# A change to a kernel

A Trainium2 kernel in Tile for eight cores. Each change is traced through the code before it is run; then its result is given, and at the end why.

## The inputs

From the reference program:

~~~python
kernel_name = 'mk_sandwich_d1_jaxref_r4_f4a655'
~~~

The reference program's inputs, by name, type and shape, before any split over the cores:

~~~text
L0_attn_x: bfloat16 [4, 1024, 256]
L0_attn_norm_w: bfloat16 [256]
L0_attn_in_proj_w: bfloat16 [256, 1024]
L0_attn_conv_w: bfloat16 [512, 1, 4]
L0_attn_dt_w: bfloat16 [512, 512]
L0_attn_dt_b: bfloat16 [512]
L0_attn_A_log: bfloat16 [512, 16]
L0_attn_B_w: bfloat16 [512, 16]
L0_attn_C_w: bfloat16 [512, 16]
L0_attn_D_skip: bfloat16 [512]
L0_attn_out_proj_w: bfloat16 [512, 256]
L0_ffn_gate_w: bfloat16 [256, 8]
L0_ffn_Wg: bfloat16 [8, 256, 704]
L0_ffn_Wu: bfloat16 [8, 256, 704]
L0_ffn_Wd: bfloat16 [8, 704, 256]
L0_ffn_Sg: bfloat16 [256, 352]
L0_ffn_Su: bfloat16 [256, 352]
L0_ffn_Sd: bfloat16 [352, 256]
~~~

## The kernel

This version passes the check below. Parts that the changes do not touch are left out, as marked.

~~~python
import contextlib
import concourse.bass as bass
import concourse.tile as tile
from concourse import mybir
from concourse.libnrt import (
    PhysicalAddress,
    TRN2_NUM_CORES_PER_NODE,
    get_dma_mask_from_physical,
    logical_to_physical_core_id,
)
from concourse.kernels.custom_comms.operand import DstId, remote_transfer
from concourse.masks import make_identity, make_upper_triangular
F32, F16, BF = mybir.dt.float32, mybir.dt.float16, mybir.dt.bfloat16
ACT = mybir.ActivationFunctionType
OP = mybir.AluOpType
GROUPS = [list(range(8))]
ET = mybir.EngineType
T, D, DI, NS, NE, IM, ISH = 1024, 256, 512, 16, 8, 704, 352
TM = 256
NCH = 4
HC = 128
CAP = 192
NOSLOT = 1000.0
IF = 640
IT = IM - IF
def input_shard_spec():
    return {
        "L0_attn_x": (("core_a", "core_b"), None, None),
        "L0_attn_dt_w": (None, "hbm"),
        "L0_attn_dt_b": ("hbm",),
        "L0_attn_A_log": ("hbm", None),
        "L0_attn_D_skip": ("hbm",),
    }
def core_at(arm, rank):
    base = arm.logical - arm.logical % 8
    return logical_to_physical_core_id((base + rank) % TRN2_NUM_CORES_PER_NODE, arm.node_id_4, trn_type="TRN2")
def kernel(tc, ins, outs):
    nc = tc.nc
    V, S, G, P, Y = nc.vector, nc.scalar, nc.gpsimd, nc.tensor, nc.sync
    I = {k.replace("L0_attn_", "").replace("L0_ffn_", ""): v for k, v in ins.items()}
# ... lines 41 to 46 left out
    with es:
# ... lines 48 to 51 left out
        dr = es.enter_context(tc.tile_pool(name="dr", bufs=1, space=bass.MemoryType.DRAM))
        pre_stack = contextlib.ExitStack()
        pre = pre_stack.enter_context(tc.sbuf_pool(name="pre", bufs=1))
        xin = pre.tile([128, 8, D], BF, name="xin")
        xsrc = I["x"][0, :, :].rearrange("(n p) d -> p n d", p=128)
        win = pre.tile([128, 2, 1024], BF, name="win")
        wsrc = I["in_proj_w"][:, :].rearrange("(k p) m -> p k m", p=128)
        cw = pre.tile([128, 4, 4], BF, name="cw")
        csrc = I["conv_w"][:, 0, :]
        wdt = pre.tile([128, 4, 256], BF, name="wdt")
        wbc = pre.tile([128, 4, 32], BF, name="wbc")
        wob = pre.tile([128, 4, 256], BF, name="wob")
        wo = cst.tile([128, 4, 256], F16, name="wo")
        alog = pre.tile([128, 2, 16], BF, name="alog")
        S.dma_start(out=xin[:, 0:4, :], in_=xsrc[:, 0:4, :])
        S.dma_start(out=alog[:], in_=I["A_log"][:, :].rearrange("(k p) s -> p k s", p=128))
        HALF = ((0, own), (1, oth))
# ... lines 69 to 72 left out
        nw = pre.tile([128, 2], BF, name="nw")
        S.dma_start(out=nw[:], in_=I["norm_w"][:].rearrange("(k p) -> p k", p=128))
        S.dma_start(out=xin[:, 4:8, :], in_=xsrc[:, 4:8, :])
# ... lines 76 to 80 left out
        dtb = pre.tile([1, 256], BF, name="dtb")
        Y.dma_start(out=dtb[:], in_=I["dt_b"][:].rearrange("(o f) -> o f", o=1))
        dsk = pre.tile([128, 2], BF, name="dsk")
        Y.dma_start(out=dsk[:], in_=I["D_skip"][:].rearrange("(k p) -> p k", p=128))
        ident = cst.tile([128, 128], F16, name="ident")
        make_identity(nc, ident[:])
        nhalf = cst.tile([128, 8], F32, name="nhalf")
        G.memset(nhalf[:], -0.5)
        cwf = pre.tile([128, 4, 4], F32, name="cwf")
        cdg = pre.tile([128, 4, 4, 128], F16, name="cdg")
        dskf = pre.tile([128, 2], F32, name="dskf")
        ddg = pre.tile([128, 2, 128], F16, name="ddg")
        nwf = pre.tile([128, 2], F32, name="nwf")
        Aexp = pre.tile([128, 2, 16], F16, name="Aexp")
        adg = pre.tile([128, 2, NS, 128], F16, name="adg")
        wgs = big.tile([128, NE - 1, 2, IF], BF, name="wg")
        wus = big.tile([128, NE - 1, 2, IF], BF, name="wu")
        gu = big.tile([128, NE, 2, 2 * IT], BF, name="gu")
        wg = [wgs[:, e] for e in range(NE - 1)]
        wu = [wus[:, e] for e in range(NE - 1)]
        sg = big.tile([128, 2, ISH], BF, name="sg")
        su = big.tile([128, 2, ISH], BF, name="su")
        sd = big.tile([128, 3, 256], BF, name="sd")
        gw = cst.tile([128, 2, 8], BF, name="gw")
        xo = cst.tile([128, NCH, D], BF, name="xo")
        def load_expert(e):
            for q, (w, n) in enumerate(((wg, "Wg"), (wu, "Wu"))):
                src = I[n][e].rearrange("(k p) i -> p k i", p=128)
                Y.dma_start(out=w[e], in_=src[:, :, 0:IF])
                Y.dma_start(out=gu[:, e, :, q * IT:(q + 1) * IT], in_=src[:, :, IF:IM])
        def load_weights(part):
            if part == 0:
                for j, o in HALF:
                    Y.dma_start(out=wob[:, 2 * j:2 * j + 2, :], in_=I["out_proj_w"][bass.ds(o, 256), :].rearrange("(k p) c -> p k c", p=128))
                Y.dma_start(out=gw[:], in_=I["gate_w"][:, :].rearrange("(k p) e -> p k e", p=128))
                Y.dma_start(out=xo[:], in_=I["x"][0, :, :].rearrange("(c hf p) d -> hf p c d", hf=2, p=128)[bass.ds(hh, 1), :, :, :].rearrange("o p c d -> (o p) c d"))
                Y.dma_start(out=sg[:, :, 0:ISH], in_=I["Sg"][:, :].rearrange("(k p) i -> p k i", p=128))
                Y.dma_start(out=su[:, :, 0:ISH], in_=I["Su"][:, :].rearrange("(k p) i -> p k i", p=128))
                Y.dma_start(out=sd[:, 0:2, :], in_=I["Sd"][0:256, :].rearrange("(k p) d -> p k d", p=128))
                Y.dma_start(out=sd[0:96, 2, :], in_=I["Sd"][256:352, :])
            for e in range(2 * part, min(2 * part + 2, NE - 1)):
                load_expert(e)
        ybuf = big.tile([128, 2, NCH, 2, HC], F16, name="ybuf")
        yrecv = big.tile([128, NCH, 2, HC], F16, name="yrecv")
        yown = big.tile([128, NCH, 2, HC], F16, name="yown")
        zT = big.tile([128, 2, 512], F16, name="zT")
        x1 = big.tile([128, NCH, D], F32, name="x1")
        zt = big.tile([128, NCH, D], F16, name="zt")
        mask = big.tile([128, NCH, 8], F16, name="mask")
        comb = big.tile([128, NCH, 8], F16, name="comb")
        posm = big.tile([128, NCH, 8], F16, name="posm")
        flag = big.tile([128, 1], mybir.dt.int32, name="flag")
        iota = cst.tile([128, CAP], F16, name="iota")
        G.iota(iota[:], pattern=[[1, CAP]], base=0, channel_multiplier=0, allow_small_or_imprecise_dtypes=True)
        upper = cst.tile([128, 128], F16, name="upper")
        make_upper_triangular(nc, upper[:], diag=False)
        ones = cst.tile([128, 128], F16, name="ones")
        G.memset(ones[:], 1.0)
        fin = big.tile([128, NCH, D], BF, name="fin")
        hv = V.snap(V.partition_id() % 2)
        def rstd_of(var_ap, eps, n, tag, mul=1.0):
            r = st.tile([128, n], F32, name=tag + str(n))
            V.tensor_scalar(out=r[:], in0=var_ap, scalar1=mul, scalar2=eps, op0=OP.mult, op1=OP.add)
            G.tensor_tensor(out=r[:], in0=r[:], in1=nhalf[:, 0:n], op=OP.pow)
            return r
        eps5 = cst.tile([128, 1], F32, name="eps5")
        G.memset(eps5[:], 1e-5)
        eps11 = cst.tile([128, 1], F32, name="eps11")
        G.memset(eps11[:], 1e-11)
        def rstd_act(var_ap, eps, n, tag, mul=1.0):
            r = st.tile([128, n], F32, name=tag + str(n))
            S.activation(out=r[:], in_=var_ap, func=ACT.Ln, scale=mul, bias=eps[:, 0:1])
            S.activation(out=r[:], in_=r[:], func=ACT.Exp, scale=-0.5)
            return r
        def stats(srcs, tag):
            n = len(srcs)
            mv = st.tile([128, n, 2], F32, name=f"mv{tag}{n}")
            s6 = st.tile([128, n, 6], F32, name=f"s6{tag}{n}")
            for i, s in enumerate(srcs):
                V.bn_stats(out=s6[:, i, :], in_=s)
            for i in range(n):
                V.bn_aggr(out=mv[:, i, :], in_=s6[:, i, :])
            return mv
        def neg_mean_r(mv, r, n, tag):
            m = st.tile([128, n], F32, name=f"nm{tag}{n}")
            V.scalar_tensor_tensor(out=m[:], in0=mv[:, :, 0], scalar=-1.0, in1=r[:], op0=OP.mult, op1=OP.mult)
            return m
        def pair_exchange(c0, c1, name):
            dst = yrecv[:, c0:c1].rearrange("p c j t -> p (c j t)")
            with tc.collective(replica_groups=GROUPS, shared_outs=[dst], sems=1, stream=name) as tcc:
                for arm in tc.SwitchCoreId([ET.Pool], n=4 * TRN2_NUM_CORES_PER_NODE):
                    rank = arm.logical % 8
                    ph = core_at(arm, rank ^ 1)
                    pa = PhysicalAddress.from_phys(ph)
                    mask = get_dma_mask_from_physical(arm.pa.phys, ph)
                    src = ybuf[:, (rank ^ 1) % 2, c0:c1].rearrange("p c j t -> p (c j t)")
                    tcc.remote_dma_fused([remote_transfer(dst_ids=[DstId(rid=pa.rid, pnc=pa.pnc)], dma_engine_mask=mask,
                                                          remote_sem=tcc.sems[0].sem, src=src, dst=dst)])
                    tcc.wait_inc(tcc.sems[0], bin(mask).count("1"), acquire=[dst])
            w = (c1 - c0) * 256
            V.tensor_copy(out=yown[:, c0:c1].rearrange("p c j t -> p (c j t)"),
                          in_=ybuf[:].rearrange("p q c j t -> p (q c j t)")[:, bass.ds(hv * 1024 + c0 * 256, w)])
# ... lines 183 to 185 left out
        py = scan_psum.enter_context(tc.psum_pool(name="py", bufs=1))
        def gate1(cs):
            ps = []
            for i, c in enumerate(cs):
                ptile = pt.tile([128, D], F32, name="ptr")
                for k in range(4):
                    src = yown if k < 2 else yrecv
                    P.matmul(ptile[:], lhsT=src[:, c, k % 2, :], rhs=wo[:, k, :], start=(k == 0), stop=(k == 3))
                ps.append(ptile)
            return ps
        def gate1s(cs, ps):
            mv = stats([p[:] for p in ps], "o")
            return rstd_act(mv[:, :, 1], eps5, len(cs), "ro")
        def gate1x(cs, ps, r):
            for i, c in enumerate(cs):
                V.scalar_tensor_tensor(out=x1[:, c, :], in0=ps[i][:], scalar=r[:, i:i + 1], in1=xo[:, c, :], op0=OP.mult, op1=OP.add)
        def gate1b(cs):
            mv = stats([x1[:, c, :] for c in cs], "z")
            return mv, rstd_act(mv[:, :, 1], eps5, len(cs), "rz")
        def normed(cs, mv, r):
            if len(cs) > 1:
                nm = neg_mean_r(mv, r, len(cs), "z")
            for i, c in enumerate(cs):
                if len(cs) > 1:
                    S.activation(out=zt[:, c, :], in_=x1[:, c, :], func=ACT.Identity, scale=r[:, i:i + 1], bias=nm[:, i:i + 1])
                else:
                    V.tensor_scalar(out=zt[:, c, :], in0=x1[:, c, :], scalar1=mv[:, i, 0:1], scalar2=r[:, i:i + 1], op0=OP.subtract, op1=OP.mult)
        def logits():
            pl = pm.tile([128, NCH, 8], F32, name="px")
            pzs = [(pt if c < 2 else py).tile([128, 2, 128], F16, name="ptr" if c < 2 else f"py{c % 2}") for c in range(NCH)]
# ... lines 216 to 218 left out
            for c in range(NCH):
                if c < NCH - 1:
                    S.activation(out=zT[:, :, c * 128:(c + 1) * 128], in_=pzs[c][:], func=ACT.Copy)
                else:
                    V.tensor_copy(out=zT[:, :, c * 128:(c + 1) * 128], in_=pzs[c][:])
                for k in range(2):
                    P.matmul(pl[:, c, :], lhsT=zT[:, k, c * 128:(c + 1) * 128], rhs=gw[:, k, :], start=(k == 0), stop=(k == 1))
            return pl
        def top2(pl):
            m8 = st.tile([128, NCH, 8], F32, name="m8")
# ... lines 229 to 231 left out
            lg = st.tile([128, NCH, 8], F32, name="lg")
            V.tensor_tensor(out=lg[:], in0=pl[:], in1=m8[:, :, 0:1].broadcast_to([128, NCH, 8]), op=OP.subtract)
            pp = pm.tile([128, NCH, 8], F32, name="pg")
            for c in range(NCH):
                P.matmul(pp[:, c, :], lhsT=upper[:], rhs=mask[:, c, :], start=True, stop=(c == 0))
                for q in range(c):
                    P.matmul(pp[:, c, :], lhsT=ones[:], rhs=mask[:, q, :], start=False, stop=(q == c - 1))
            S.activation(out=lg[:], in_=lg[:], func=ACT.Exp)
            m2 = st.tile([128, NCH, 8], F32, name="m2")
            V.tensor_scalar(out=m2[:], in0=mask[:], scalar1=-NOSLOT, scalar2=NOSLOT, op0=OP.mult, op1=OP.add)
            V.tensor_tensor(out=posm[:], in0=pp[:], in1=m2[:], op=OP.add)
            return lg
        def shares(lg):
            V.tensor_tensor(out=lg[:], in0=lg[:], in1=mask[:], op=OP.mult)
            den = st.tile([128, NCH, 1], F32, name="den")
            V.tensor_reduce(out=den[:], in_=lg[:], axis=mybir.AxisListType.X, op=OP.add)
            V.reciprocal(out=den[:], in_=den[:])
            V.tensor_tensor(out=comb[:], in0=lg[:], in1=den[:].broadcast_to([128, NCH, 8]), op=OP.mult)
        def overflow_flag():
            pn = pm.tile([128, 8], F32, name="pg")
            for q in range(NCH):
                P.matmul(pn[:], lhsT=ones[:], rhs=mask[:, q, :], start=(q == 0), stop=(q == NCH - 1))
            mx = st.tile([128, 1], F32, name="mx")
            V.tensor_reduce(out=mx[:], in_=pn[:], axis=mybir.AxisListType.X, op=OP.max)
            V.tensor_scalar(out=flag[:], in0=mx[:], scalar1=CAP + 0.5, scalar2=None, op0=OP.is_gt)
        with tc.sbuf_pool(name="ph", bufs=1) as ph, tc.sbuf_pool(name="wk1", bufs=2) as wk, tc.sbuf_pool(name="w3", bufs=3) as w3, tc.sbuf_pool(name="wb", bufs=1) as wb:
            xnT = ph.tile([128, 2, T], F16, name="xnT")
            xi = ph.tile([128, 4, 4 + T], F16, name="xi")
            V.memset(xi[:, :, 0:4], 0.0)
            xc = ph.tile([128, 4, NCH, TM], F16, name="xc")
            dts = ph.tile([128, 2, NCH, 3, HC], F16, name="dts")
            us = ph.tile([128, 2, NCH, 2, HC], F16, name="us")
            ucb = {}
            ones16 = ph.tile([16, 128], F32, name="ones16")
            V.memset(ones16[:], 1.0)
            ones1 = ph.tile([1, TM], BF, name="ones1")
            V.memset(ones1[:], 1.0)
            bcd = dr.tile([NCH, 32, TM], F16, name="bcd")
            bbs, cbs, abs_, bus, hls = {}, {}, {}, {}, {}
            def norm_tiles(lo, hi, act):
                mv = stats([xin[:, t, :] for t in range(lo, hi)], f"p{lo}")
                if act:
                    r2 = rstd_act(mv[:, :, 1], eps11, hi - lo, f"rp{lo}", mul=1.0 + 1e-6)
                else:
                    r2 = rstd_of(mv[:, :, 1], 1e-11, hi - lo, f"rp{lo}", mul=1.0 + 1e-6)
                return mv, r2
            def xn_part(lo, base, mv, r2):
                ptr = pt.tile([128, 2, 256], F16, name="ptr")
                for t in range(lo, lo + 2):
                    xn = wk.tile([128, D], F16, name="xn")
                    V.tensor_scalar(out=xn[:], in0=xin[:, t, :], scalar1=mv[:, t - base, 0:1], scalar2=r2[:, t - base:t - base + 1], op0=OP.subtract, op1=OP.mult)
                    for k in range(2):
                        P.transpose(ptr[:, k, (t - lo) * 128:(t - lo + 1) * 128], xn[:, k * 128:(k + 1) * 128], ident[:])
                return lo, ptr
            def xn_copy(part, eng):
                lo, ptr = part
                for k in range(2):
                    dst = xnT[:, k, lo * 128:lo * 128 + 256]
                    if eng is S:
                        S.activation(out=dst, in_=ptr[:, k, :], func=ACT.Copy, scale=nwf[:, k:k + 1])
                    else:
                        V.tensor_scalar(out=dst, in0=ptr[:, k, :], scalar1=nwf[:, k:k + 1], scalar2=None, op0=OP.mult)
            def gate(j, t0, n, name, dst):
                pg = (pt if name == "ptr" else pm).tile([128, n], F32, name=name)
                for k in range(2):
                    P.matmul(pg[:], lhsT=win[:, k, 512 + j * 128:512 + (j + 1) * 128], rhs=xnT[:, k, t0:t0 + n], start=(k == 0), stop=(k == 1))
                S.activation(out=dst, in_=pg[:], func=ACT.Silu)
            def inner(j, t0, n, name, src):
                px = pm.tile([128, n], F32, name=name)
                for k in range(2):
                    P.matmul(px[:], lhsT=win[:, k, j * 128:(j + 1) * 128], rhs=xnT[:, k, t0:t0 + n], start=(k == 0), stop=(k == 1))
                V.tensor_tensor(out=xi[:, j, 4 + t0:4 + t0 + n], in0=src, in1=px[:], op=OP.mult)
            def conv(c, j, name):
                t0 = c * TM
                pc = pm.tile([128, TM], F32, name=name)
                for k in range(4):
                    P.matmul(pc[:], lhsT=cdg[:, j, k, :], rhs=xi[:, j, t0 + 1 + k:t0 + 1 + k + TM], start=(k == 0), stop=(k == 3))
                S.activation(out=xc[:, j, c, :].rearrange("p (r k) -> p r k", r=2), in_=pc[:].rearrange("p (k r) -> p r k", r=2), func=ACT.Copy)
            prs, pcs = {}, {}
            def bcproj(c, names):
                pb = pm.tile([32, TM], F32, name=names[0])
                for k in range(4):
                    P.matmul(pb[:], lhsT=wbc[:, k, :], rhs=xc[:, k, c, :], start=(k == 0), stop=(k == 3))
                bc = wk.tile([32, TM], F16, name="bc")
                S.activation(out=bc[:], in_=pb[:], func=ACT.Copy)
                Y.dma_start(out=bcd[c], in_=bc[:])
                pc = pm.tile([16, HC], F32, name=names[1])
                for k in range(4):
                    P.matmul(pc[:], lhsT=wbc[:, k, 16:32], rhs=xc[:, k, c, 0:HC], start=(k == 0), stop=(k == 3))
                ce = wk.tile([16, HC], F32, name="ce")
                S.activation(out=ce[:], in_=pc[:], func=ACT.Copy)
                prs[c] = bc, ce
            def bcast(c):
                bbs[c] = wb.tile([128, NS, TM], F16, name="bb")
                cbs[c] = wk.tile([128, NS, TM], F16, name="cb")
                step = 8 if c == 0 else 16
                for s0 in range(0, 16, step):
                    Y.dma_start(out=bbs[c][:, s0:s0 + step, :], in_=bcd[c, s0:s0 + step, :].partition_broadcast(128))
                Y.dma_start(out=cbs[c][:], in_=bcd[c, 16:32, :].partition_broadcast(128))
            pds = {}
            def dt_mm(c, j, name):
                pd = pm.tile([128, TM], F32, name=name)
                for k in range(4):
                    P.matmul(pd[:], lhsT=wdt[:, k, j * 128:(j + 1) * 128], rhs=xc[:, k, c, :], start=(k == 0), stop=False)
                P.matmul(pd[:], lhsT=dtb[0:1, j * 128:(j + 1) * 128], rhs=ones1[:], start=False, stop=True)
                sp = wk.tile([128, TM], F32, name="sp")
                pds[c, j] = pd, sp
                S.activation(out=sp[:], in_=pd[:], func=ACT.Abs)
            def dt_log(c, j):
                pd, sp = pds[c, j]
                S.activation(out=sp[:], in_=sp[:], func=ACT.Exp, scale=-1.0)
                S.activation(out=sp[:], in_=sp[:], func=ACT.Ln, bias=1.0)
            def dt_max(c, j):
                pd, sp = pds[c, j]
                V.scalar_tensor_tensor(out=dts[:, j, c, 0:2, :].rearrange("p r k -> p (r k)"), in0=pd[:], scalar=0.0, in1=sp[:], op0=OP.max, op1=OP.add)
                V.tensor_tensor(out=dts[:, j, c, 2, :], in0=dts[:, j, c, 0, :], in1=dts[:, j, c, 1, :], op=OP.add)
            def u_mul(c, j):
                V.tensor_tensor(out=us[:, j, c].rearrange("p r k -> p (r k)"), in0=dts[:, j, c, 0:2, :].rearrange("p r k -> p (r k)"), in1=xc[:, j, c, :], op=OP.mult)
            def cb_pr(c):
                bc, ce = prs[c]
                prs[c] = wk.tile([16, HC], F32, name="pr")
                V.tensor_tensor(out=prs[c][:], in0=bc[0:16, 0:HC], in1=ce[:], op=OP.mult)
            def cb_mm(c, name):
                pcb = pm.tile([128, HC], F32, name=name)
                P.matmul(pcb[:], lhsT=ones16[:], rhs=prs[c][:], start=True, stop=True)
                prs[c] = pcb
            def cb_mul(c):
                ucb[c] = wk.tile([128, 2, HC], F16, name="ucb")
                V.tensor_tensor(out=ucb[c][:], in0=us[:, :, c, 0, :], in1=prs[c][:].unsqueeze(1).broadcast_to([128, 2, HC]), op=OP.mult)
            def exps(u, s0, s1):
                i, j = u // 2, u % 2
                if s0 == 0:
                    abs_[u] = w3.tile([128, 3, NS, HC], F16, name="ab")
                for s in range(s0, s1):
                    pe = pt.tile([128, 3, HC], F32, name="ptr")
                    P.matmul(pe[:].rearrange("p r k -> p (r k)"), lhsT=adg[:, j, s, :], rhs=dts[:, j, i].rearrange("p r k -> p (r k)"), start=True, stop=True)
                    S.activation(out=abs_[u][:, :, s, :], in_=pe[:], func=ACT.Exp, scale=-1.0)
            def bmul(u, s0=0, s1=NS):
                i, j = u // 2, u % 2
                if s0 == 0:
                    bus[u] = wb.tile([128, 2, NS, HC], F16, name="bu")
                for r in range(2):
                    V.tensor_tensor(out=bus[u][:, r, s0:s1, :], in0=us[:, j, i, r, :].unsqueeze(1).broadcast_to([128, s1 - s0, HC]), in1=bbs[i][:, s0:s1, r * HC:(r + 1) * HC], op=OP.mult)
            def tmul(u, s0=0, s1=NS):
                V.tensor_tensor(out=bus[u][:, 0, s0:s1, :], in0=bus[u][:, 0, s0:s1, :], in1=abs_[u][:, 1, s0:s1, :], op=OP.mult)
            def first(u, s0=0, s1=NS):
                if u >= 2:
                    if s0 == 0:
                        hls[u, "p"] = wk.tile([128, NS, 1], F16, name="hp")
                    V.tensor_tensor(out=hls[u, "p"][:, s0:s1, :], in0=abs_[u][:, 2, s0:s1, 0:1], in1=hls[u - 2][:, s0:s1, :], op=OP.mult)
                V.memset(abs_[u][:, 2, s0:s1, 0:1], 0.0)
            pbs = {}
            def bb(u, q):
                px = pm.tile([128, 4, HC], F32, name="px")
                pf = px[:].rearrange("p s k -> p (s k)")
                ss = slice(4 * q, 4 * q + 4)
                P.matmul(pf, lhsT=ident[:], rhs=bus[u][:, 1, ss, :].rearrange("p s k -> p (s k)"), start=True, stop=False)
                if u >= 2:
                    P.matmul(px[:, :, 0:1], lhsT=ident[:], rhs=hls[u, "p"][:, ss, :], start=False, stop=False)
                P.matmul(pf, lhsT=ident[:], rhs=bus[u][:, 0, ss, :].rearrange("p s k -> p (s k)"), start=False, stop=True)
                pbs[u, q] = pf
            def scan(u, q):
                ap = abs_[u][:, 2, 4 * q:4 * q + 4, :].rearrange("p s k -> p (s k)")
                V.tensor_tensor_scan(out=ap, data0=ap, data1=pbs[u, q], initial=0.0, op0=OP.mult, op1=OP.add)
                if q == 3 and u < 2 * NCH - 2:
                    hls[u] = wk.tile([128, NS, 1], F16, name=f"hl{u % 2}")
                    V.tensor_copy(out=hls[u][:], in_=abs_[u][:, 2, :, HC - 1:HC])
            def gmul(u, eng, s0=0, s1=NS):
                eng.tensor_tensor(out=abs_[u][:, 0, s0:s1, :], in0=abs_[u][:, 0, s0:s1, :], in1=cbs[u // 2][:, s0:s1, 0:HC], op=OP.mult)
            def ceven(u, eng, s0=0, s1=NS):
                a = abs_[u]
                if u < 2:
                    eng.memset(a[:, 0, s0:s1, 0:1], 0.0)
                else:
                    eng.tensor_tensor(out=a[:, 0, s0:s1, 0:1], in0=a[:, 0, s0:s1, 0:1], in1=hls[u - 2][:, s0:s1, :], op=OP.mult)
                eng.tensor_tensor(out=a[:, 0, s0:s1, 1:HC], in0=a[:, 0, s0:s1, 1:HC], in1=a[:, 2, s0:s1, 0:HC - 1], op=OP.mult)
            def codd(u, s0=0, s1=NS):
                V.tensor_tensor(out=abs_[u][:, 1, s0:s1, :], in0=abs_[u][:, 2, s0:s1, :], in1=cbs[u // 2][:, s0:s1, HC:TM], op=OP.mult)
            def ysum_parts(u):
                c, j = u // 2, u % 2
                pyt = []
                def head():
                    pyt.append(py.tile([128, TM], F32, name="py0"))
                    P.matmul(pyt[0][:], lhsT=ddg[:, j, :], rhs=xc[:, j, c, :], start=True, stop=False)
                    P.matmul(pyt[0][:, 0:HC], lhsT=ident[:], rhs=ucb[c][:, j, :], start=False, stop=False)
                def part(s0):
                    for s in range(s0, s0 + 4):
                        P.matmul(pyt[0][:].rearrange("p (r k) -> p r k", r=2), lhsT=ident[:], rhs=abs_[u][:, 0:2, s, :], start=False, stop=(s == NS - 1))
                def tail():
                    for q in range(2):
                        S.activation(out=ybuf[:, q, c, j, :].rearrange("p (k r) -> p r k", r=2), in_=pyt[0][:].rearrange("p (r q k) -> p q r k", r=2, q=2)[:, q], func=ACT.Copy)
                return [head] + [lambda s0=s0: part(s0) for s0 in range(0, NS, 4)] + [tail]
            def run(steps):
                for f in steps:
                    f()
            def weave(u, others, begin=0, per=1):
                k = 0
                for s in range(begin, NS):
                    exps(u, s, s + 1)
                    if s > begin + 1:
                        for f in others[k:k + per]:
                            f()
                        k += per
                run(others[k:])
            for q in range(14):
                warm = pm.tile([128, 512], F32, name="px")
                P.matmul(warm[:], lhsT=ident[:], rhs=ident[:].unsqueeze(1).broadcast_to([128, 4, 128]), start=True, stop=True)
            NLE = "natural_log_exp_and_others"
            S.preload_act_table_set(NLE)
            S.activation(out=Aexp[:], in_=alog[:], func=ACT.Exp)
            mv0, r0 = norm_tiles(0, 4, True)
            junk = st.tile([128, 8], F32, name="junk")
            S.activation(out=junk[:], in_=nhalf[:], func=ACT.Silu)
            V.tensor_copy(out=nwf[:], in_=nw[:])
            def junk_mm(n):
                for q in range(n):
                    warm = pm.tile([128, 512], F32, name="px")
                    P.matmul(warm[:], lhsT=ident[:], rhs=ident[:].unsqueeze(1).broadcast_to([128, 4, 128]), start=True, stop=True)
            sA = zt
            sB = [zT[:, 0, :], zT[:, 1, :]] + [yown[:].rearrange("p c j t -> p (c j t)")[:, q * 512:(q + 1) * 512] for q in range(2)]
# ... lines 452 to 455 left out
            for j in range(4):
                if j < 2:
                    for k in range(4):
                        V.tensor_scalar(out=cdg[:, j, k, :], in0=ident[:], scalar1=cwf[:, j, k:k + 1], scalar2=None, op0=OP.mult)
                else:
                    G.tensor_tensor(out=cdg[:, j], in0=ident[:].unsqueeze(1).broadcast_to([128, 4, 128]), in1=cwf[:, j, :].unsqueeze(2).broadcast_to([128, 4, 128]), op=OP.mult)
            xn_copy(xp, V)
            sgs = [wk.tile([128, TM], F16, name=f"sg{j % 2}") for j in range(4)]
            for j in range(4):
                gate(j, 0, TM, "pg", sgs[j][:])
                inner(j, 0, TM, "px", sgs[j][:])
            for j in range(4):
                gate(j, 256, 256, "ptr", sA[:, j, :])
            mv1, r1 = norm_tiles(4, 8, False)
            for j in range(2):
                for q in range(2):
                    G.tensor_tensor(out=adg[:, j, q * 8:q * 8 + 8], in0=ident[:].unsqueeze(1).broadcast_to([128, 8, 128]),
                                    in1=Aexp[:, j, q * 8:q * 8 + 8].unsqueeze(2).broadcast_to([128, 8, 128]), op=OP.mult)
            for j in range(4):
                conv(0, j, "px" if j % 2 else "pg")
            bcproj(0, ("pg", "px"))
            bcast(0)
            S.preload_act_table_set(NLE)
            xp = xn_part(4, 4, mv1, r1)
            dt_mm(0, 0, "pg")
            dt_log(0, 0)
            dt_mm(0, 1, "px")
            xn_copy(xp, V)
            xp = xn_part(6, 4, mv1, r1)
            dt_max(0, 0)
            u_mul(0, 0)
            cb_pr(0)
            xn_copy(xp, V)
            load_weights(0)
            load_weights(1)
            exps(0, 0, 3)
            dt_log(0, 1)
            for j in range(4):
                inner(j, 256, 256, "pg", sA[:, j, :])
            cb_mm(0, "pg")
            def chain(q):
                bmul(0, 4 * q, 4 * q + 4)
                tmul(0, 4 * q, 4 * q + 4)
                first(0, 4 * q, 4 * q + 4)
            def cd_steps(c):
                steps = [lambda j=j: conv(c, j, "pg") for j in range(4)]
                steps += [lambda: dt_mm(c, 0, "pg"), lambda: dt_mm(c, 1, "pg")]
                return steps + [lambda: dt_log(c, 0), lambda: dt_log(c, 1), lambda: (bcproj(c, ("px", "px")), bcast(c))]
            def cd_end(c):
                for j in range(2):
                    dt_max(c, j)
                for j in range(2):
                    u_mul(c, j)
            def mix(a, b):
                for k in range(max(len(a), len(b))):
                    run(a[k:k + 1] + b[k:k + 1])
            def decays(u, s0, s1):
                return [lambda s=s: exps(u, s, s + 1) for s in range(s0, s1)]
            def decays(u, s0, s1):
                return [lambda s=s: exps(u, s, s + 1) for s in range(s0, s1)]
            def nxt(u):
                bmul(u)
                tmul(u)
                first(u)
                gmul(u, G)
            exps(0, 3, 16)
            chain(0)
            chain(1)
            bb(0, 0)
            bb(0, 1)
            dt_max(0, 1)
            chain(2)
            scan(0, 0)
            exps(1, 0, 3)
            bb(0, 2)
            chain(3)
            scan(0, 1)
            exps(1, 3, 6)
            bb(0, 3)
            gmul(0, G)
            scan(0, 2)
            scan(0, 3)
            u_mul(0, 1)
            cb_mul(0)
            ceven(0, G)
            exps(1, 6, 16)
            cd = cd_steps(1)
            run(cd[:6])
            bmul(1)
            codd(0)
            tmul(1)
            first(1)
            gmul(1, G)
            gb = lambda j, h: gate(j, 512 + h * 256, 256, "ptr", sB[j][:, h * 256:(h + 1) * 256])
            xb = lambda j, h: inner(j, 512 + h * 256, 256, "pg", sB[j][:, h * 256:(h + 1) * 256])
            bb(1, 0)
            bb(1, 1)
            run(cd[6:])
            scan(1, 0)
            cd_end(1)
            cb_pr(1)
            exps(2, 0, 3)
            bb(1, 2)
            scan(1, 1)
            exps(2, 3, 6)
            cb_mm(1, "pg")
            bb(1, 3)
            scan(1, 2)
            V.tensor_copy(out=dskf[:], in_=dsk[:])
            for j in range(2):
                V.tensor_scalar(out=ddg[:, j, :], in0=ident[:], scalar1=dskf[:, j:j + 1], scalar2=None, op0=OP.mult)
            cb_mul(1)
            scan(1, 3)
            ceven(1, G)
            codd(1)
            mix(decays(2, 6, 16), ysum_parts(0))
            for q in range(3):
                gb(q, 0)
            nxt(2)
            bb(2, 0)
            bb(2, 1)
            scan(2, 0)
            gb(3, 0)
            for j in range(4):
                gb(j, 1)
            S.preload_act_table_set(NLE)
            bb(2, 2)
            scan(2, 1)
            xb(0, 0)
            xb(1, 0)
            exps(3, 0, 5)
            bb(2, 3)
            scan(2, 2)
            xb(2, 0)
            xb(3, 0)
            exps(3, 5, 7)
            scan(2, 3)
            ceven(2, G)
            codd(2)
            cd = cd_steps(2)
            ys = ysum_parts(1)
            mix(decays(3, 7, 16), ys[:2] + cd[:4] + ys[2:])
            run(cd[4:6])
            nxt(3)
            wsum = pre.tile([128, 4], F32, name="wsum")
            V.tensor_reduce(out=wsum[:], in_=wob[:], axis=mybir.AxisListType.X, op=OP.add)
            G.tensor_scalar(out=wsum[:], in0=wsum[:], scalar1=-1.0 / D, scalar2=None, op0=OP.mult)
            G.tensor_tensor(out=wo[:], in0=wob[:], in1=wsum[:].unsqueeze(2).broadcast_to([128, 4, D]), op=OP.add)
            U = 2 * NCH
            for u in range(3, U - 1):
                c = u // 2 + 1
                bb(u, 0)
                bb(u, 1)
                if u in (3, 5):
                    run(cd[6:])
                scan(u, 0)
                if u in (3, 5):
                    cd_end(c)
                    cb_pr(c)
                ahead = 3 if u in (4, 6) else 0
                ex = decays(u + 1, ahead, 16)
                run(ex[0:3])
                bb(u, 2)
                scan(u, 1)
                run(ex[3:5])
                if u == 3:
                    xb(0, 1)
                    xb(1, 1)
                bb(u, 3)
                scan(u, 2)
                if u == 3:
                    xb(2, 1)
                    xb(3, 1)
                if u in (3, 5):
                    cb_mm(c, "pg")
                scan(u, 3)
                ceven(u, G)
                codd(u)
                if u in (3, 5):
                    cb_mul(c)
                ys = ysum_parts(u - 1)
                if u == 4:
                    cd = cd_steps(3)
                    mix(ex[5:], ys[:2] + cd[:4] + ys[2:])
                    run(cd[4:6])
                    load_weights(3)
                else:
                    mix(ex[5:], ys)
                if u == 3:
                    load_weights(2)
                nxt(u + 1)
                if u in (3, 5):
                    exps(u + 2, 0, 3)
            u = U - 1
            pair_exchange(0, 3, "pairA")
            bb(u, 0)
            bb(u, 1)
            scan(u, 0)
            ys = ysum_parts(u - 1)
            run(ys[:2])
            bb(u, 2)
            scan(u, 1)
            codd(u, 0, 4)
            bb(u, 3)
            run(ys[2:])
            scan(u, 2)
            codd(u, 4, 8)
            ceven(u, G, 0, 8)
            psA = gate1([0, 1, 2])
            scan(u, 3)
            ceven(u, V, 8, 16)
            codd(u, 8, 16)
            A, B = [0, 1, 2], [3]
            ys = ysum_parts(u)
            run(ys[:-1])
            ro = gate1s(A, psA)
            run(ys[-1:])
            gate1x(A, psA, ro)
            pair_exchange(3, 4, "pairB")
# ... lines 675 to 685 left out
        py = es.enter_context(tc.psum_pool(name="pyf", bufs=1))
        fw = es.enter_context(tc.sbuf_pool(name="fw", bufs=1))
        fk = es.enter_context(tc.sbuf_pool(name="fk", bufs=2))
        wd = fw.tile([128, NE, 6, 256], BF, name="wd")
        pmat = fw.tile([128, NCH, NE * CAP], F16, name="pmat")
        pwt = fw.tile([128, NCH, NE * CAP], F16, name="pwt")
        NT = NE * CAP // 128
        pT = fw.tile([128, NT, 512], F16, name="pT")
        dS = fw.tile([128, NT, D], F16, name="dS")
        ovf = fw.tile([128, NCH, D], F16, name="ovf")
        hbs = fw.tile([128, 3, 512], BF, name="hbs")
        every = fw.tile([128, NCH, 7, D], BF, name="every")
        for ws, n in ((wg, "Wg"), (wu, "Wu")):
            wl = fw.tile([128, 2, IF], BF, name=n)
            ws.append(wl[:])
        def build_p(e):
            V.tensor_tensor(out=pmat[:, :, e * CAP:(e + 1) * CAP], in0=iota[:].unsqueeze(1).broadcast_to([128, NCH, CAP]),
                            in1=posm[:, :, e:e + 1].broadcast_to([128, NCH, CAP]), op=OP.is_equal)
        def build_pw(e):
            sl = slice(e * CAP, (e + 1) * CAP)
            G.tensor_tensor(out=pwt[:, :, sl], in0=pmat[:, :, sl], in1=comb[:, :, e:e + 1].broadcast_to([128, NCH, CAP]), op=OP.mult)
        def glu_tail(e, xk, dst):
            pg = pm.tile([128, 2, CAP], F32, name="pg")
            pu = pm.tile([128, 1, CAP], F32, name="px")
            for ps, i, w in ((pg, 1, gu[:, e]), (pg, 0, wg[e][:, :, IF - 128:IF]), (pu, 0, wu[e][:, :, IF - 128:IF])):
                for k in range(2):
                    P.matmul(ps[:, i, :], lhsT=w[:, k, :], rhs=xk(k), start=(k == 0), stop=(k == 1))
            sl = fk.tile([128, 2, CAP], F32, name="sl")
            S.activation(out=sl[IT:128, 1, :], in_=pg[0:IT, 1, :], func=ACT.Silu)
            V.tensor_tensor(out=dst[IT:128, 5, :], in0=sl[IT:128, 1, :], in1=pg[IT:128, 1, :], op=OP.mult)
            S.activation(out=sl[:, 0, :], in_=pg[:, 0, :], func=ACT.Silu)
            V.tensor_tensor(out=dst[:, 4, :], in0=sl[:, 0, :], in1=pu[:, 0, :], op=OP.mult)
        def glu(W1, W2, xk, n, dst, dims, first=0):
            ms = [(m, min(128, dims - m * 128)) for m in range((dims + 127) // 128)]
            per = 2 if 2 * n <= 512 else 1
            for a in range(first, len(ms), per):
                grp = ms[a:a + per]
                pg = pm.tile([128, per, n], F32, name="pg")
                pu = pm.tile([128, per, n], F32, name="px")
# ... lines 725 to 728 left out
                sl = fk.tile([128, per, n], F32, name="sl" if n == CAP else "slw")
# ... lines 730 to 732 left out
                for si, M in parts:
                    S.activation(out=sl[0:M, si, :], in_=pg[0:M, si, :], func=ACT.Silu)
                    V.tensor_tensor(out=dst[0:M, a + si.start:a + si.stop, :], in0=sl[0:M, si, :], in1=pu[0:M, si, :], op=OP.mult)
        load_expert(NE - 1)
# ... lines 737 to 741 left out
        pg = pm.tile([128, 512], F32, name="pg")
        pu = pm.tile([128, 512], F32, name="px")
# ... lines 744 to 746 left out
        sl = fk.tile([128, 1, 512], F32, name="slw")
        S.activation(out=sl[:, 0, :], in_=pg[:], func=ACT.Silu)
        build_p(0)
        build_p(1)
# ... lines 751 to 772 left out
        with tc.collective(replica_groups=GROUPS, shared_outs=[every[:]], sems=NCH, stream="fin") as cc:
            xgs, hbe = {}, {}
            def gather(e):
                px = pt.tile([128, 2, CAP], F32, name="ptr")
                for k in range(2):
                    for t in range(NCH):
                        P.matmul(px[:, k, :], lhsT=zt[:, t, k * 128:(k + 1) * 128], rhs=pmat[:, t, e * CAP:(e + 1) * CAP], start=(t == 0), stop=(t == NCH - 1))
                xgs[e] = fk.tile([128, 2, CAP], F16, name="xg")
                S.activation(out=xgs[e][:], in_=px[:], func=ACT.Copy)
            def expert(e):
                hbe[e] = fk.tile([128, 6, CAP], BF, name="hb")
                glu(wg[e], wu[e], lambda k: xgs[e][:, k, :], CAP, hbe[e], IF - 128)
                glu_tail(e, lambda k: xgs[e][:, k, :], hbe[e])
            def transp(j):
                ptp = pt.tile([128, 512], F16, name="ptr")
                for t in range(NCH):
                    P.transpose(ptp[:, t * 128:(t + 1) * 128], pwt[:, t, j * 128:(j + 1) * 128], ident[:])
                S.activation(out=pT[:, j, :], in_=ptp[:], func=ACT.Copy)
            def rows(m):
                return slice(0 if m < 5 else IT, 128)
            def down(e):
                j = 3 * (e // 2) + 2 * (e % 2)
                s0 = IT * (e % 2)
                pdn = py.tile([128, D], F32, name=f"py{j % 2}")
                for m in range(6):
                    P.matmul(pdn[:], lhsT=hbe[e][rows(m), m, s0:s0 + 128], rhs=wd[rows(m), e, m, :], start=(m == 0), stop=(m == 5))
                S.activation(out=dS[:, j, :], in_=pdn[:], func=ACT.Copy)
            def down_shared(e):
                j = 3 * (e // 2) + 1
                pdn = py.tile([128, D], F32, name=f"py{j % 2}")
                for m in range(6):
                    for q, s0 in ((0, 128), (1, 0)):
                        P.matmul(pdn[q * 64:q * 64 + 64, :], lhsT=hbe[e + q][rows(m), m, s0:s0 + 64], rhs=wd[rows(m), e + q, m, :], start=(m == 0), stop=(m == 5))
                S.activation(out=dS[:, j, :], in_=pdn[:], func=ACT.Copy)
            gather(0)
            gather(1)
# ... lines 809 to 827 left out
            down(NE - 1)
            glu(sg[:], su[:], lambda k: zT[:, k, :], 512, hbs[:], ISH, first=1)
            full = nc.values_load(flag[0:1, 0:1], engines=[ET.PE, ET.Activation, ET.DVE], min_val=0, max_val=1)
            with tc.If(full > 0):
                cov = fw.tile([128, NCH, 8], F16, name="cov")
                V.tensor_scalar(out=cov[:], in0=posm[:], scalar1=CAP - 0.5, scalar2=None, op0=OP.is_gt)
                V.tensor_tensor(out=cov[:], in0=cov[:], in1=comb[:], op=OP.mult)
                combT = fw.tile([8, 512], F16, name="combT")
                pcT = pt.tile([8, 512], F16, name="ptr")
# ... lines 837 to 839 left out
                sel = fw.tile([8, 8, 128], F16, name="sel")
                V.tensor_copy(out=sel[:], in_=ident[0:8, 0:8].unsqueeze(2).broadcast_to([8, 8, 128]))
                acc = [(py if t < 2 else pt).tile([128, D], F32, name=f"py{t}" if t < 2 else "ptr") for t in range(4)]
                for e in range(NE):
                    hb = fw.tile([128, 6, 512], BF, name="hbd")
                    xs = fw.tile([128, 2, 512], F16, name="xs")
                    pcb = pm.tile([128, 512], F32, name="px")
                    P.matmul(pcb[:], lhsT=sel[:, e, :], rhs=combT[:], start=True, stop=True)
                    V.tensor_tensor(out=xs[:], in0=zT[:], in1=pcb[:].unsqueeze(1).broadcast_to([128, 2, 512]), op=OP.mult)
                    for m in range(6):
# ... lines 850 to 852 left out
                        pg = pm.tile([128, 512], F32, name="pg")
                        pu = pm.tile([128, 512], F32, name="px")
# ... lines 855 to 858 left out
                        sl = fw.tile([128, 512], F32, name="sld")
                        S.activation(out=sl[up], in_=pg[lo], func=ACT.Silu)
                        V.tensor_tensor(out=hb[up, m, :], in0=sl[up], in1=pu[up], op=OP.mult)
                    for m in range(6):
                        for t in range(4):
                            P.matmul(acc[t][:], lhsT=hb[rows(m), m, t * 128:(t + 1) * 128], rhs=wd[rows(m), e, m, :], start=(e == 0 and m == 0), stop=(e == NE - 1 and m == 5))
                for t in range(4):
                    V.tensor_copy(out=ovf[:, t, :], in_=acc[t][:])
            S.preload_act_table_set("natural_log_exp_and_others")
            for t in range(NCH):
                po = pm.tile([128, D], F32, name="pg" if t % 2 else "px")
# ... lines 870 to 872 left out
                for m in range(3):
                    K = min(128, ISH - m * 128)
# ... lines 875 to 877 left out
                f = fk.tile([128, D], F32, name="f")
# ... lines 879 to 882 left out
~~~

## The check

Each version is built for the chip and then run in the instruction-level simulator with its race detector on. The run must end, and the outputs must be finite and agree with the reference within bounds. A version can fail by a data race, a semaphore race, a deadlock, NaN or inf, wrong values, a read of memory that it has not written, or a refusal by the build. The simulator fills memory that was never written with NaN and refuses most reads of bytes that still belong to an earlier tile. Tile gives a tile its slot at its first write; tiles of one tag take their slots in the order in which the code first writes them, while other ready work may be reordered; a deadlock over slots is found when the kernel is built.

## Change 1, to the kernel above

~~~diff
--- before.py
+++ after.py
@@ -363,6 +363,9 @@
                 if s0 == 0:
                     abs_[u] = w3.tile([128, 3, NS, HC], F16, name="ab")
                 for s in range(s0, s1):
+                    if u > 0 and s % 2:
+                        S.activation(out=abs_[u][:, :, s, :], in_=dts[:, j, i], func=ACT.Exp, scale=Aneg[:, j, s:s + 1])
+                        continue
                     pe = pt.tile([128, 3, HC], F32, name="ptr")
                     P.matmul(pe[:].rearrange("p r k -> p (r k)"), lhsT=adg[:, j, s, :], rhs=dts[:, j, i].rearrange("p r k -> p (r k)"), start=True, stop=True)
                     S.activation(out=abs_[u][:, :, s, :], in_=pe[:], func=ACT.Exp, scale=-1.0)
@@ -439,6 +442,8 @@
             NLE = "natural_log_exp_and_others"
             S.preload_act_table_set(NLE)
             S.activation(out=Aexp[:], in_=alog[:], func=ACT.Exp)
+            Aneg = pre.tile([128, 2, 16], F32, name="Aneg")
+            G.tensor_scalar(out=Aneg[:], in0=Aexp[:], scalar1=-1.0, scalar2=None, op0=OP.mult)
             mv0, r0 = norm_tiles(0, 4, True)
             junk = st.tile([128, 8], F32, name="junk")
             S.activation(out=junk[:], in_=nhalf[:], func=ACT.Silu)
@@ -498,9 +503,8 @@
                 tmul(0, 4 * q, 4 * q + 4)
                 first(0, 4 * q, 4 * q + 4)
             def cd_steps(c):
-                steps = [lambda j=j: conv(c, j, "pg") for j in range(4)]
-                steps += [lambda: dt_mm(c, 0, "pg"), lambda: dt_mm(c, 1, "pg")]
-                return steps + [lambda: dt_log(c, 0), lambda: dt_log(c, 1), lambda: (bcproj(c, ("px", "px")), bcast(c))]
+                conv4 = [lambda j=j: conv(c, j, "pg") for j in range(4)]
+                return conv4, [lambda: (bcproj(c, ("pg", "pg")), bcast(c))], [lambda j=j: dt_mm(c, j, "pg") for j in range(2)]
             def cd_end(c):
                 for j in range(2):
                     dt_max(c, j)
@@ -511,13 +515,14 @@
                     run(a[k:k + 1] + b[k:k + 1])
             def decays(u, s0, s1):
                 return [lambda s=s: exps(u, s, s + 1) for s in range(s0, s1)]
-            def decays(u, s0, s1):
-                return [lambda s=s: exps(u, s, s + 1) for s in range(s0, s1)]
+            def half(u, h):
+                tmul(u, 8 * h, 8 * h + 8)
+                first(u, 8 * h, 8 * h + 8)
             def nxt(u):
                 bmul(u)
-                tmul(u)
-                first(u)
+                half(u, 0)
                 gmul(u, G)
+                codd(u - 1)
             exps(0, 3, 16)
             chain(0)
             chain(1)
@@ -538,36 +543,33 @@
             u_mul(0, 1)
             cb_mul(0)
             ceven(0, G)
-            exps(1, 6, 16)
-            cd = cd_steps(1)
-            run(cd[:6])
-            bmul(1)
-            codd(0)
-            tmul(1)
-            first(1)
-            gmul(1, G)
+            conv4, bc1, dt2 = cd_steps(1)
+            mix(decays(1, 6, 16), conv4)
+            nxt(1)
             gb = lambda j, h: gate(j, 512 + h * 256, 256, "ptr", sB[j][:, h * 256:(h + 1) * 256])
             xb = lambda j, h: inner(j, 512 + h * 256, 256, "pg", sB[j][:, h * 256:(h + 1) * 256])
             bb(1, 0)
             bb(1, 1)
-            run(cd[6:])
+            run(bc1 + dt2)
+            for j in range(2):
+                dt_log(1, j)
             scan(1, 0)
-            cd_end(1)
-            cb_pr(1)
-            exps(2, 0, 3)
+            half(1, 1)
             bb(1, 2)
             scan(1, 1)
-            exps(2, 3, 6)
-            cb_mm(1, "pg")
+            cd_end(1)
+            exps(2, 0, 4)
             bb(1, 3)
             scan(1, 2)
+            exps(2, 4, 6)
+            cb_pr(1)
+            cb_mm(1, "pg")
             V.tensor_copy(out=dskf[:], in_=dsk[:])
             for j in range(2):
                 V.tensor_scalar(out=ddg[:, j, :], in0=ident[:], scalar1=dskf[:, j:j + 1], scalar2=None, op0=OP.mult)
-            cb_mul(1)
             scan(1, 3)
             ceven(1, G)
-            codd(1)
+            cb_mul(1)
             mix(decays(2, 6, 16), ysum_parts(0))
             for q in range(3):
                 gb(q, 0)
@@ -575,27 +577,26 @@
             bb(2, 0)
             bb(2, 1)
             scan(2, 0)
+            half(2, 1)
             gb(3, 0)
             for j in range(4):
                 gb(j, 1)
             S.preload_act_table_set(NLE)
             bb(2, 2)
             scan(2, 1)
-            xb(0, 0)
-            xb(1, 0)
-            exps(3, 0, 5)
+            exps(3, 0, 3)
             bb(2, 3)
             scan(2, 2)
-            xb(2, 0)
-            xb(3, 0)
-            exps(3, 5, 7)
+            exps(3, 3, 5)
             scan(2, 3)
             ceven(2, G)
-            codd(2)
-            cd = cd_steps(2)
+            for j in range(4):
+                xb(j, 0)
+            conv4, bc1, dt2 = cd_steps(2)
             ys = ysum_parts(1)
-            mix(decays(3, 7, 16), ys[:2] + cd[:4] + ys[2:])
-            run(cd[4:6])
+            mix(decays(3, 5, 16), ys[:2] + conv4 + ys[2:3] + bc1 + ys[3:4] + dt2 + ys[4:])
+            for j in range(2):
+                dt_log(2, j)
             nxt(3)
             wsum = pre.tile([128, 4], F32, name="wsum")
             V.tensor_reduce(out=wsum[:], in_=wob[:], axis=mybir.AxisListType.X, op=OP.add)
@@ -606,41 +607,37 @@
                 c = u // 2 + 1
                 bb(u, 0)
                 bb(u, 1)
-                if u in (3, 5):
-                    run(cd[6:])
                 scan(u, 0)
                 if u in (3, 5):
                     cd_end(c)
-                    cb_pr(c)
+                half(u, 1)
                 ahead = 3 if u in (4, 6) else 0
                 ex = decays(u + 1, ahead, 16)
-                run(ex[0:3])
+                run(ex[0:4])
                 bb(u, 2)
                 scan(u, 1)
-                run(ex[3:5])
-                if u == 3:
-                    xb(0, 1)
-                    xb(1, 1)
+                run(ex[4:6])
                 bb(u, 3)
                 scan(u, 2)
-                if u == 3:
-                    xb(2, 1)
-                    xb(3, 1)
                 if u in (3, 5):
+                    cb_pr(c)
                     cb_mm(c, "pg")
                 scan(u, 3)
                 ceven(u, G)
-                codd(u)
                 if u in (3, 5):
                     cb_mul(c)
+                if u == 3:
+                    for j in range(4):
+                        xb(j, 1)
                 ys = ysum_parts(u - 1)
                 if u == 4:
-                    cd = cd_steps(3)
-                    mix(ex[5:], ys[:2] + cd[:4] + ys[2:])
-                    run(cd[4:6])
+                    conv4, bc1, dt2 = cd_steps(3)
+                    mix(ex[6:], ys[:2] + conv4 + ys[2:3] + bc1 + ys[3:4] + dt2 + ys[4:])
+                    for j in range(2):
+                        dt_log(3, j)
                     load_weights(3)
                 else:
-                    mix(ex[5:], ys)
+                    mix(ex[6:], ys)
                 if u == 3:
                     load_weights(2)
                 nxt(u + 1)
@@ -648,16 +645,18 @@
                     exps(u + 2, 0, 3)
             u = U - 1
             pair_exchange(0, 3, "pairA")
+            ys = ysum_parts(u - 1)
             bb(u, 0)
             bb(u, 1)
             scan(u, 0)
-            ys = ysum_parts(u - 1)
             run(ys[:2])
+            half(u, 1)
             bb(u, 2)
             scan(u, 1)
             codd(u, 0, 4)
+            run(ys[2:3])
             bb(u, 3)
-            run(ys[2:])
+            run(ys[3:])
             scan(u, 2)
             codd(u, 4, 8)
             ceven(u, G, 0, 8)
~~~

### Trace

1. Hunks in order.
 - `exps`: for `u > 0` and odd `s`, one ScalarE Exp reads `dts[:, j, i]` directly with `scale=Aneg[:, j, s:s + 1]`. No `ptr` bank, no matmul.
 - `Aneg`: new `pre` tile [128, 2, 16] F32, written by GpSimd from `Aexp`.
 - `cd_steps`: returns three lists; `bcproj` moves from `px` to `pg` and, with `bcast`, before `dt_mm`; `dt_log` is left to callers.
 - A duplicate `decays` goes. `half` splits `tmul`/`first` into states 0-7 and 8-15. `nxt(u)` does half 0 and takes `codd(u - 1)`.
 - Units 1, 2, the loop 3..6 and unit 7 are reordered: `half(u, 1)` after `scan(u, 0)`, `xb` moved, `bcast(2)` and `bcast(3)` moved ahead of `nxt`.

2. The direct decay. `dts` is [128, 2, 4, 3, 128], so `dts[:, j, i]` is [128, 3, 128], matching `abs_[u][:, :, s, :]`. The old path was exp(-(diag(Aexp)·dts)). The new one is exp(Aneg·dts) with Aneg = -Aexp widened from the same F16 value. The Trainium skill says ACTIVATE computes `func(scale * in + bias)` and takes scale as a per-partition pointer. `rz` already serves as an F32 pointer scale in `normed`. Same number up to rounding.

3. Who writes `Aneg` before its first read? The `G.tensor_scalar` stands directly after the `Aexp` activation; the first read is `exps(1, 0, 3)`, s=1. Both operands are in SBUF, legal for GpSimd. Tile tracks the write and the read. `adg` is in the same pool and is read by even `s` to the end of unit 7, so `pre` is still open.

4. Space for 128 bytes more. Per partition, with small tiles rounded to 32: `cst` 5376, `pre` 26240 + 128 = 26368, `big` 62944, `ph` 31776, `wk` 2 × 12896 = 25792, `w3` 36864, `wb` 16384. The sum is 205504. Usable is about 208 KiB, leaving about 7,300 for `st` and pools opened in unprinted lines. The `st` tiles are tens of bytes to 128 each. The exact total cannot be closed, but 128 bytes is small growth.

5. Is half 1 ready when `bb(u, 2)` reads it? `bb(u, q)` reads `bus[u][:, 0, 4q:4q+4]` and `hls[u, "p"]` over the same states. For q=0,1 these are states 0-7, written by half 0 in `nxt(u)`. For q=2,3, `half(u, 1)` precedes `bb(u, 2)` in unit 1 (after `scan(1, 0)`), unit 2, loop units 3..6 and unit 7. `first` allocates `hp` only at s0 == 0, so half 1 fills the same tile. `scan(u, 0)` touches states 0-3 of row 2 only, so the later `first` on 8-15 still reads the original decay before zeroing it.

6. Can `codd` now destroy something? It overwrites `abs_[u][:, 1]`, which `tmul` reads. `codd(u-1)` in `nxt(u)` comes after `half(u-1, 1)` and `scan(u-1, 3)`. For u=1, `chain` did all of unit 0's `tmul`. Readers: `ysum_parts(0)` follows `nxt(1)`; `ysum_parts(1)` follows `nxt(2)`; in the loop `ysum_parts(u-1)` follows `nxt(u)`; `ysum_parts(6)` follows `nxt(7)`. Unit 7 keeps its own three `codd` calls covering 0-4, 4-8, 8-16.

7. `ab` slots, three. `abs_[3]` first written at `exps(3, 0, 3)` needs `abs_[0]`, last read by `ysum_parts(0)` beside `decays(2, 6, 16)`: earlier. `abs_[4]` needs `ysum_parts(1)`, in the mix before the loop. `abs_[5]`, at the end of u=3, needs `ysum_parts(2)` in the same trip. `abs_[7]`, at the end of u=5, needs `ysum_parts(4)`, just run. `ex[0:4]` and `ex[4:6]` then `ex[6:]` cover every state: at u=4, 3..6, 7..8, 9..15.

8. `pg` banks. `gate1` holds three `ptr` tiles and `py0` takes a bank, so with eight banks `pm` can hold at most two of each tag. Can two held `pd` tiles stop something that `dt_max` needs? Unit 1's order is four convs, `pb`, `pc`, `pd0`, `pd1`, then `cd_end(1)`, then `cb_mm`. Between the `pd` writes and `dt_max` stand only `px` and `ptr` users. At chunk 2, `xb(j, 0)` comes before the convs; the next `pg` is `cb_mm` after `cd_end(2)`. Chunk 3 is alike, and `xb(j, 1)` follows `cb_mul(2)`, which frees `pcb`. No cycle.

9. `bb` in `wb`, bufs=1: the sharpest place. `bcast(2)` now runs inside `mix(decays(3, 5, 16), ...)`, but `bmul(3)`, in the later `nxt(3)`, still reads `bbs[1]`. Does the DMA into `bbs[2]` overwrite it, or wait in a ring? The slot is given only once every accessor of `bbs[1]` is done, so the DMA waits for `bmul(3)`. What does `bmul(3)` need? `us[:, 1, 1]` from `cd_end(1)`, `bbs[1]` from `bcast(1)`, and the `bu` slot, freed by `bb(2, 3)`. None comes from `bcast(2)`, nor from anything queued behind it on SP: `cbs[2]` is first read by `gmul(4, G)`. VectorE work before `bmul(3)` needs none of it either, and `dt2` reads `xc`, not `bbs`. The wait ends.

10. The same for `bcast(3)` at u=4: it waits for `bmul(5)` in `nxt(5)`, which needs `bbs[2]`, `us` of chunk 2 and `bu` after `bb(4, 3)`. SP's `load_weights(3)` behind it feeds no unit-5 work. `bcast(1)` follows `nxt(1)` in the text. `cb` has two slots: `cbs[2]` needs `codd(1)`, in `nxt(2)`; `cbs[3]` needs `codd(3)`, in `nxt(4)`. Both are earlier.

11. Convolution inputs. `conv(2, j)` reads `xi` columns 513..771 and `xb(j, 0)` writes 516..771 just before it; 513..515 come from `inner(j, 256, ...)`. `xb(j, 1)` at u=3 precedes `cd_steps(3)` at u=4. `sB` lies in `zT` and `yown`; its last read, `xb(3, 1)`, is ahead of `pair_exchange`.

12. Remaining tiles. `cb_pr(c)` follows `bcproj(c)` and precedes `bcproj(c+1)`, so `bc` and `ce` (two slots) turn over. `ucb[2]` needs `ysum_parts(1)`, `ucb[3]` needs `ysum_parts(3)`; both precede. `dt_log(c)` always precedes `cd_end(c)`, and `cd_end(c)` precedes `exps(2c, ...)`. Pair A sends chunks 0-2, complete after `ysum_parts(5)` at u=6.

13. Forecast: no fault found. The riskiest access is the `bcast(2)` write into the single `bb` slot ahead of `bmul(3)`; it closes because `bmul(u)` in `nxt(u)` depends on nothing that the waiting DMA produces. The remaining doubt is the unprinted pool sizes.

Verdict before the run: it passes the check (chance of passing: 85 in 100).

### Result

The version passed the check.

## Why change 1 passed

A near version deadlocked:

~~~text
concourse.bass_interp.DeadlockException: Deadlock detected!
Tile pg_689 (needed by I-690, InstMatmult from kernel.py::314) is waiting for a slot of tag 'pg' (without tag= or offset=, a tile's tag is its name) of pool 'pms' (bufs=2); all of that tag's slots are held by pg_673, pg_681.
If the tiles on a line above must be live at the same time, raise bufs= for their tag or give some of them another tag.
Core 0, ins I-691, InstMatmult from kernel.py::314 deadlocked waiting for instruction I-690, InstMatmult from kernel.py::314 to start in instruction I-691
[cut]
~~~

From that version to this one:

~~~diff
--- before.py
+++ after.py
@@ -551,5 +551,5 @@
             bb(1, 0)
             bb(1, 1)
-            run(dt2 + bc1)
+            run(bc1 + dt2)
             for j in range(2):
                 dt_log(1, j)
~~~

The risky place is the PSUM tag `pg`, which the message gives two slots. Each `dt_mm` holds one until `dt_max` reads `pd`, and `bcproj` now asks for `pg` twice.

`run(bc1 + dt2)` lets `pb` and `pc` go first. Each is freed once its matmuls and its ScalarE copy are done. The two `pd` tiles then take the slots. `dt_log(1, j)` and `cd_end(1)` follow with no further `pg` request.

With `run(dt2 + bc1)` both `pd` tiles came first. The message shows pg_673 and pg_681 holding the tag and pg_689 waiting. The ids step by eight, which fits `dt_mm` (a tile, five matmuls, the `sp` tile, the Abs), so pg_689 is the next request, `pb`. Line 314, counted back from the hunk header at line 363, is indeed the `pb` matmul in `bcproj`.

The likely cycle is this: `pb` waits for `dt_max`. `dt_max` needs `dt_log`. `dt_log` stands behind the copy of `pb` on ScalarE. The message does not print this half.

For chunks 1 to 3 the kernel before the change took `px` for `bcproj` and ran it after `dt_log`. The deciding rule, from the code and the message, is that a tile must not wait for a slot whose release depends on that tile itself or on work held behind its users in an engine's fixed order.

On a chip. No chip run of this version is shown, and a pass in the simulator leaves that open.

The trace in hindsight. The forecast was right. Step 8 decided it: it asked whether two held `pd` tiles could stop what `dt_max` needs, and closed that with the order `pb`, `pc`, `pd0`, `pd1`. It did not mention that `dt_log` sits behind the ScalarE copies of `pb` and `pc`, the likely link that closes the loop in the near version.

The space total recounts to 205504, with about 7,300 left below about 208 KiB, and the `ab` slot and convolution column counts also hold. Step 4 rested on left-out pools, and step 8 inferred two slots per tag; the message confirms bufs=2 for `pg`. The result settles the doubt about space in step 13.

To carry over. When a change reorders producers that share a PSUM tag, count the tiles still held at each new request, and check that the engine work releasing them is not queued behind a consumer of the waiting tile.
